# A change to a kernel

A Trainium2 kernel in Tile for eight cores. Each change is traced through the code before it is run; then its result is given, and at the end why.

## The inputs

From the reference program:

~~~python
kernel_name = 'mk_cond_seq_d2_seqx_r4_29cc88'
~~~

The reference program's inputs, by name, type and shape, before any split over the cores:

~~~text
x: bfloat16 [2, 1024, 288]
cond_1152: bfloat16 [2, 288]
L0_cond_P: bfloat16 [288, 64]
L0_cond_W: bfloat16 [2016, 288]
L0_cond_b: bfloat16 [2016]
L1_cond_qkv_w: bfloat16 [288, 864]
L1_cond_qkv_b: bfloat16 [864]
L1_cond_proj_w: bfloat16 [288, 288]
L1_cond_proj_b: bfloat16 [288]
L1_cond_fc1_w: bfloat16 [288, 1152]
L1_cond_fc1_b: bfloat16 [1152]
L1_cond_fc2_w: bfloat16 [1152, 288]
L1_cond_fc2_b: bfloat16 [288]
L1_cond_ada_w: bfloat16 [288, 1728]
L1_cond_ada_b: bfloat16 [1728]
~~~

## The kernel

This version passes the check below. Parts that the changes do not touch are left out, as marked.

~~~python
import numpy as np
from concourse import mybir
import concourse.bass as bass
F32 = mybir.dt.float32
BF = mybir.dt.bfloat16
FH = mybir.dt.float16
FR = mybir.dt.float32r
OP = mybir.AluOpType
AF = mybir.ActivationFunctionType
AX = mybir.AxisListType
NSQ = 3
N_CHOL = 4
N_FAST = 7
N_SWEEP = 10
ADA = (0, 480, 960, 1248)
BIG = 2.0 ** 100
SHIFT = 20.0
SCALE = 18 ** -0.5
LN_SET = "natural_log_exp_and_others"
GELU_SET = "gelu_and_others"
FLIM = 6 * 128 - 0.5
def input_shard_spec():
    return {"x": ("core_a", None, None), "cond_1152": ("core_a", None)}
def _pack(parts, dtype=np.float32):
    off, cols = {}, 0
    for k, v in parts.items():
        off[k] = (cols, v.shape[0], v.shape[1])
        cols += v.shape[1]
    arr = np.zeros((max(v.shape[0] for v in parts.values()), cols), np.float32)
    for k, v in parts.items():
        o, r, w = off[k]
        arr[:r, o:o + w] = v
    return arr, off
def _consts():
    i = np.arange(64)
    eye = np.eye(64)
    up = (i[None, :] > i[:, None]).astype(np.float64)
    a = {"i3": 3.0 * eye, "im3": -3.0 * eye, "ident": eye, "negI": -eye, "mchol": -(up + 0.5 * eye),
         "negM1": -up, "mhI": -0.5 * eye, "i5": 5.0 * eye}
    iu, ju = np.triu_indices(64, 1)
    st = np.concatenate([eye, eye], 0)
    sel = np.zeros((128, 4))
    sel[np.arange(4) * 32, np.arange(4)] = 1.0
    b = {"stk": st, "nstk": -st, "sel": sel}
    p = np.arange(128)
    perm1 = np.zeros((128, 128))
    r8, q, s = p // 16, (p // 4) % 4, p % 4
    perm1[p, q * 32 + s * 8 + r8] = 1.0
    permo = np.zeros((128, 128))
    g, h, t4 = p // 64, (p // 4) % 16, p % 4
    permo[p, h * 8 + g * 4 + t4] = 1.0
    mq = np.zeros((128, 64))
    mk = np.zeros((128, 64))
    tt = np.arange(64) % 4
    for qq in range(4):
# ... lines 56 to 59 left out
        mk[32 * qq + 4] = -BIG
    c = {"identb": np.eye(128), "perm1": perm1,
         "permo": permo, "mq": mq, "mk": mk}
    n = np.arange(64)
    hot = np.stack([iu.reshape(126, 16, 1) == n, ju.reshape(126, 16, 1) == n], 1).astype(np.float16)
    return _pack(a), _pack(b), _pack(c), hot.reshape(126, 2048)
def kernel(tc, ins, outs):
    import ml_dtypes
    nc = tc.nc
    V, S, G, T = nc.vector, nc.scalar, nc.gpsimd, nc.tensor
# ... lines 70 to 76 left out
    with tc.sbuf_pool(name="sb", bufs=1) as sp, tc.sbuf_pool(name="wk", bufs=3) as wk, \
            tc.psum_pool(name="pp", bufs=1) as pp:
        def ps(tag, shape, dt=F32, bufs=1):
            return pp.tile(list(shape), dt, tag=tag, name=tag + "t", bufs=bufs)
        def small(shape, dt=F32):
            return pp.tile(list(shape), dt, tag="s", name="st", bufs=2)
# ... lines 83 to 85 left out
        Pt = sp.tile([96, 3, 64], BF, name="Pt")
        dma(Pt[:], ins["L0_cond_P"][:, :].rearrange("(c p) d -> p c d", p=96))
        ca = sp.tile([64, a_arr.shape[1]], F32, name="ca")
        dma2(ca[:], adram[:, :])
        cc_ = sp.tile([96, 3], BF, name="cc_")
        dma(cc_[:], ins["cond_1152"][0, :].rearrange("(c p) -> p c", p=96))
        cstc = sp.tile([128, c_arr.shape[1]], BF, name="cstc")
        dma2(cstc[:], cdram[:, :])
        cb = sp.tile([128, b_arr.shape[1]], F32, name="cb")
# ... lines 95 to 98 left out
        xA = sp.tile([128, 2, 288], BF, name="xA")
        dma(xA[:], x0.rearrange("(j k p) f -> j p k f", j=4, k=2)[bass.ds(j, 1)].rearrange("o p k f -> (o p) k f"))
        Wt = sp.tile([126, 16, 288], BF, name="Wt")
        wsrc = ins["L0_cond_W"][:, :].rearrange("(p i) f -> p i f", i=16)
        dma(Wt[:, 0:8, :], wsrc[:, 0:8, :])
        aw = sp.tile([96, 3, 1728], BF, name="aw")
# ... lines 105 to 107 left out
        ab = sp.tile([1, 1728], BF, name="ab")
        dma(ab[:], ins["L1_cond_ada_b"][:].unsqueeze(0))
        dma(Wt[:, 8:16, :], wsrc[:, 8:16, :])
        bt = sp.tile([126, 16], BF, name="bt")
        dma(bt[:], ins["L0_cond_b"][:].rearrange("(p i) -> p i", i=16))
        W16 = sp.tile([96, 3, 896], FH, name="W16")
        G.memset(W16[:, :, 864:896], 0.0)
        mIJ = sp.tile([126, 2, 16, 64], FH, name="mIJ")
        dma(mIJ[:].rearrange("p a i n -> p (a i n)"), hdram[:, :])
        qkb = sp.tile([65, 864], BF, name="qkb")
        dma(qkb[64:65, :], ins["L1_cond_qkv_b"][:].unsqueeze(0))
        xB = sp.tile([128, 2, 288], BF, name="xB")
        xbv = x0.rearrange("(h j rh t) f -> j rh h t f", h=16, j=4, rh=2, t=8)
        for rh in range(2):
            dma(xB[:, rh, :], xbv[bass.ds(j, 1), rh].rearrange("o h t f -> (o h) t f"))
        pw = sp.tile([96, 3, 288], BF, name="pw")
        dma(pw[:], ins["L1_cond_proj_w"][:, :].rearrange("(c p) n -> p c n", p=96))
        rows = sp.tile([1, 2, 288], BF, name="rows")
        dma(rows[:, 0, :], ins["L1_cond_proj_b"][:].unsqueeze(0))
        dma(rows[:, 1, :], ins["L1_cond_fc2_b"][:].unsqueeze(0))
        f2 = sp.tile([128, 9, 288], BF, name="f2")
        dma(f2[:], ins["L1_cond_fc2_w"][:, :].rearrange("(m p) n -> p m n", p=128))
        f1 = sp.tile([97, 3, 1152], BF, name="f1")
        dma(f1[0:96], ins["L1_cond_fc1_w"][:, :].rearrange("(c p) n -> p c n", p=96))
        dma(f1[96:97, 2, :], ins["L1_cond_fc1_b"][:].unsqueeze(0))
        def CA(name):
            o, r, w = a_off[name]
            return ca[0:r, o:o + w]
        def CC(name):
            o, r, w = c_off[name]
            return cstc[0:r, o:o + w]
        cbr = sp.tile([128, 132], FR, name="cbr")
        stk, nstk = cbr[:, 0:64], cbr[:, 64:128]
        sel = sp.tile([128, 4], FH, name="sel")
        selb = sp.tile([128, 2, 128], FH, name="selb")
        identb, perm1, permo = CC("identb"), CC("perm1"), CC("permo")
        mq, mk = CC("mq"), CC("mk")
        ident64 = CA("ident")
        def const(val, name, shape=(128, 1), dt=F32, eng=V):
            t_ = sp.tile(list(shape), dt, name=name)
            eng.memset(t_[:], val)
            return t_
        car = sp.tile([64, 4, 64], FR, name="car")
        i3r, im3r, identr, negIr = (car[:, k, :] for k in range(4))
        sil = sp.tile([126, 288], F32, name="sil")
        dg = sp.tile([96, 3, 96], FR, name="dg")
        onesb = const(1.0, "onesb", (128, 128), BF)
        onesr = sp.tile([96, 128], FR, name="onesr")
# ... lines 156 to 163 left out
        def tl(shape, dt, name):
            if name not in cache:
                cache[name] = sp.tile(list(shape), dt, name=name)
            return cache[name]
# ... lines 168 to 172 left out
        Tq = sp.tile([65, 896], FH, name="Tq")
        G.memset(Tq[:, 864:896], 0.0)
        d0 = sp.tile([64, 65], F32, name="d0")
        dn = d0[:, 64:65]
        XT = sp.tile([64, 64], F32, name="XT")
        XTb = sp.tile([64, 64], FH, name="XTb")
        PTf = sp.tile([64, 64], F32, name="PTf")
        dcol = sp.tile([64, 1], F32, name="dcol")
        adT = sp.tile([96, 18], F32, name="adT")
        EXT = sp.tile([64, 1153], FH, name="EXT")
        G0 = sp.tile([64, 1153], FH, name="G0")
        RTI = sp.tile([64, 64], F32, name="RTI")
        xAT = sp.tile([96, 3, 256], BF, name="xAT")
        xBT = sp.tile([96, 3, 256], BF, name="xBT")
        xcT = sp.tile([96, 3, 256], FH, name="xcT")
        sumx = sp.tile([128, 320], F32, name="sumx")
        msq = sp.tile([128, 320], F32, name="msq")
        zt = sp.tile([64, 512], FH, name="zt")
        gate = sp.tile([128, 2, 288], F32, name="gate")
        grow = sp.tile([1, 2, 288], BF, name="grow")
        S.copy(car[:].rearrange("p a b -> p (a b)"), ca[:, 0:256])
        def chain():
            P2 = sp.tile([96, 3, 64], BF, name="P2")
            V.tensor_tensor(P2[:], Pt[:], Pt[:], OP.mult)
            g = small([64, 64])
            for c in range(3):
                T.matmul(g[:], Pt[:, c, :], Pt[:, c, :], start=(c == 0), stop=(c == 2))
            gn = small([64, 65])
            for c in range(3):
# ... lines 202 to 207 left out
            Gn = tl([64, 64], F32, "Gn")
            V.scalar_tensor_tensor(Gn[:], g[:], dn, d0[:, 0:64], OP.mult, OP.mult)
            mch, im3 = CA("mchol"), CA("im3")
            St_ = sp.tile([64, 64], FR, name="St_")
            V.tensor_tensor(St_[:], Gn[:], im3, OP.add)
            TX = wk.tile([64, 128], FR, name="TX")
# ... lines 214 to 216 left out
            for it in range(N_CHOL):
                FT = wk.tile([64, 64], FR, name="FT")
                V.tensor_tensor(FT[:], St, mch, OP.mult)
                if it < N_CHOL - 1:
                    if it > 0:
                        Smt = wk.tile([64, 64], FR, name="Sm")
                        V.tensor_copy(Smt[:], St)
                        Sm = Smt[:]
                        TXn = wk.tile([64, 128], FR, name="TX")
                        V.tensor_copy(TXn[:, 64:128], sp2[:, 64:128])
                        TX = TXn
                    tp = small([64, 64])
                    T.matmul(tp[:], i3r, FT[:], start=True, stop=False)
                    T.matmul(tp[:], Sm, FT[:], start=False, stop=True)
                    sp2 = small([64, 128])
                    T.matmul(sp2[:, 0:64], im3r, identr, start=True, stop=False, skip_group_check=True)
                    yield 0.13, 0.11, 0
                    V.tensor_copy(TX[:, 0:64], tp[:])
                    T.matmul(sp2[:], FT[:], TX[:], start=False, stop=True, skip_group_check=True)
                    St = sp2[:, 0:64]
                    yield (0.4, 0.11, 0.06) if it < N_CHOL - 2 else (0.27, 0.06, 0)
                else:
                    TX = wk.tile([64, 128], FR, name="TX")
# ... lines 240 to 243 left out
            XT0 = sp.tile([64, 64], F32, name="XT0")
# ... lines 245 to 251 left out
            YX = sp.tile([64, 128], F32, name="YX")
# ... lines 253 to 260 left out
            V.tensor_copy(XT[:], xt[:])
            G.tensor_copy(XTb[:], XT[:])
            done.add("xt")
            q1 = small([64, 128])
# ... lines 265 to 268 left out
            QQ = tl([64, 128], F32, "QQ")
            V.scalar_tensor_tensor(QQ[:, 0:64], q1[:, 0:64], 0.5, CA("mhI"), OP.mult, OP.add)
            V.tensor_scalar(QQ[:, 64:128], q1[:, 64:128], 0.5, None, OP.mult)
            QQr = sp.tile([64, 128], FR, name="QQr")
# ... lines 273 to 277 left out
            for it in range(N_SWEEP + 1):
# ... lines 279 to 282 left out
                mp = wk.tile([64, 1], F32, name="mp")
                junk = wk.tile([64, 64], F32, name="junk")
# ... lines 285 to 287 left out
                uh = wk.tile([64, 1], F32, name="uh")
                V.scalar_tensor_tensor(uh[:], mp[:], -0.5, mp[:], OP.is_ge, OP.add)
                Uo = wk.tile([64, 64], dt_, name="Uo" + "er"[fast])
                V.tensor_tensor(Uo[:], rs[:, 0:64], negM1, OP.mult)
                rec = wk.tile([64, 1], F32, name="rec")
                V.reciprocal(rec[:], uh[:])
                LT = wk.tile([64, 64], dt_, name="LT" + "er"[fast])
# ... lines 295 to 298 left out
                if it + 1 < N_SWEEP:
                    rsn = small([64, 128])
                    nf = it + 1 < N_FAST
                    T.matmul(rsn[:], negIr if nf else negI, QQr[:] if nf else QQ[:], start=True, stop=False)
            V.tensor_scalar(dcol[:], mp[:], -0.5, 2.0, OP.is_ge, OP.mult)
            V.tensor_scalar(dcol[:], dcol[:], -1.0, None, OP.add)
            mpe = tl([64, 1], F32, "mpe")
            G.tensor_copy(mpe[:], mp[:])
            rse = tl([64, 128], F32, "rse")
            S.copy(rse[:], rs[:])
        def D(pe=0.0, ops=(), tags="", hold=False, dep=True):
            return pe, [(o[0], float(o[1:])) for o in ops], tags, hold, dep
        zrs, xcfs, done = [], [], set()
        def wait(*names):
            return names
        def th_p():
            yield D(0.3, ["A.2", "A.38"], "M")
            ptp = ps("M", (64, 288), BF)
            for c in range(3):
                T.transpose(ptp[:, 96 * c:96 * c + 96], Pt[:, c, :], identb[0:96, 0:96])
            S.activation(PTf[:], ptp[:, 0:64], AF.Copy, scale=dn)
            S.activation(EXT[:, 864:1152], ptp[:], AF.Copy, scale=dn)
            yield D(0.2, ["A.1", "G.5"], "E")
            pmp = ps("E", (96, 65))
            for c in range(3):
                T.matmul(pmp[:, 0:64], onesb[0:96, 0:96], Pt[:, c, :], start=(c == 0), stop=(c == 2))
            pm = sp.tile([96, 64], F32, name="pm")
            S.activation(pm[:], pmp[:, 0:64], AF.Copy, scale=1.0 / 288)
            G.tensor_tensor(Pc[:], Pt[:], pm[:].unsqueeze(1).broadcast_to([96, 3, 64]), OP.subtract)
            yield D(0.2, ["A.14"], "E")
            cs = ps("E", (64, 1))
            for c in range(3):
                T.matmul(cs[:], Pt[:, c, :], onesb[0:96, 0:1], start=(c == 0), stop=(c == 2))
            S.activation(EXT[:, 1152:1153], cs[:], AF.Copy, scale=dn)
        Pc = sp.tile([96, 3, 64], F32, name="Pc")
        sc = sp.tile([96, 3, 3], F32, name="sc")
        cTb = sp.tile([96, 3], BF, name="cTb")
        cT = sc[:, 2, :]
        vI = sp.tile([126, 16, 64], FH, name="vI")
        vt = sp.tile([126, 16], F32, name="vt")
        VD = (1, 3, 5, 7, 9, 11, 13, 15)
        VP = (0, 2, 4, 6, 8, 10, 12, 14)
        def th_s():
# ... lines 342 to 346 left out
            yield D(0, ["D.37"])
            V.tensor_tensor(dg[:], identb[0:96, 0:96].unsqueeze(1).broadcast_to([96, 3, 96]), cT.unsqueeze(2).broadcast_to([96, 3, 96]), OP.mult)
            yield D(0.26, ["A.3"], "K")
            sib = ps("K", (126, 288))
# ... lines 351 to 353 left out
        def th_dve():
            yield wait("sil")
            for i in VD:
                yield D(0, ["D.37"], dep=False)
                pv = wk.tile([126, 288], BF, name="pv")
                V.scalar_tensor_tensor(pv[:], Wt[:, i, :], 1.0, sil[:], OP.mult, OP.mult, accum_out=vt[:, i:i + 1])
            done.add("vd")
        def th_pool():
            yield wait("sil")
            for i in VP:
                yield D(0, ["G.7", "A.43"], dep=(i == VP[-1]))
                pr = wk.tile([126, 288], F32, name="pr")
                G.tensor_tensor(pr[:], Wt[:, i, :], sil[:], OP.mult)
                pj_ = wk.tile([126, 288], BF, name="pj_")
                S.activation(pj_[:], pr[:], AF.Copy, accum_out=vt[:, i:i + 1])
            done.add("vp")
        def th_e():
            yield wait("vd", "vp")
            yield D(0, ["G.23"])
            G.tensor_copy(cbr[:], cb[:])
# ... lines 374 to 376 left out
            for k in range(2):
                q4 = slice(4 * k, 4 * k + 4)
                yield D(0, ["G.57"], dep=False)
                G.tensor_tensor(vI[:, q4, :], mIJ[:, 0, q4, :], vt[:, q4].unsqueeze(2).broadcast_to([126, 4, 64]), OP.mult)
            yield wait("vi")
            yield D(0.22, [], "E", True, False)
            Aps = ps("E", (128, 64))
# ... lines 384 to 396 left out
            B1 = sp.tile([64, 64], FR, name="B1")
# ... lines 398 to 401 left out
            B2 = sp.tile([64, 64], FR, name="B2")
# ... lines 403 to 407 left out
            B3 = sp.tile([64, 64], FR, name="B3")
            B4 = tl([64, 64], FR, "B4")
            B4s = sp.tile([64, 64], FR, name="B4s")
# ... lines 411 to 413 left out
            pl = sp.tile([64, 4, 64], FR, name="pl")
# ... lines 415 to 425 left out
            eos = sp.tile([64, 128], F32, name="eos")
            S.copy(eos[:], eo[:])
            RR = wk.tile([64, 2, 64], FR, name="RR")
            G.tensor_tensor(RR[:, 0, :], eos[:, 0:64], eos[:, 64:128], OP.add)
            G.tensor_tensor(RR[:, 1, :], eos[:, 0:64], eos[:, 64:128], OP.subtract)
            for k in range(NSQ):
# ... lines 432 to 436 left out
                if k < NSQ - 1:
                    RR = wk.tile([64, 2, 64], FR, name="RR")
# ... lines 439 to 442 left out
        def th_vi():
            yield wait("vt")
            for k in range(4):
                yield D(0, ["A.28"])
                for i in (8 + 2 * k, 9 + 2 * k):
                    S.activation(vI[:, i, :], mIJ[:, 0, i, :], AF.Copy, scale=vt[:, i:i + 1])
            done.add("vi")
        xsq = sp.tile([96, 3, 256], BF, name="xsq")
        def sums(src, dst):
            sm = ps("M", (128, 320))
            for c in range(3):
                if c:
                    yield D(0.27, ["A.32"] if c == 2 else [], "M", c < 2, c == 2)
                for q in range(4):
                    T.matmul(sm[32 * q:32 * q + 32, 0:64], onesb[0:96, 0:32], src[:, c, 64 * q:64 * q + 64],
                             start=(c == 0), stop=False, skip_group_check=True)
                T.matmul(sm[:, 64:320], onesb[0:96, 0:128], src[:, c, :], start=False, stop=(c == 2), skip_group_check=True)
            S.activation(dst[:], sm[:], AF.Copy, scale=1.0 / 288)
        def th_x():
            yield D(0.22, ["A.26"], "Q", True, False)
            tp = ps("Q", (96, 4, 256))
            for c in range(3):
                for k in range(2):
                    T.matmul(tp[:, 2 * c % 3, :].rearrange("p (q k n) -> p k q n", q=4, k=2)[:, k], xA[:, k, 96 * c:96 * c + 96], perm1, start=True, stop=True)
                S.copy(xAT[:, c, :], tp[:, 2 * c % 3, :])
                if c < 2:
                    yield D(0.22, ["A.26"], "Q", c < 1, True)
            done.add("xat")
            yield D(0.27, [], "M", True, False)
            yield from sums(xAT, sumx)
            xcf = sp.tile([96, 3, 256], F32, name="xcf")
            for c in range(3):
                yield D(0, ["D.34"] if c == 1 else ["G.65"], dep=(c == 2))
                (V if c == 1 else G).tensor_tensor(xcf[:, c, :], xAT[:, c, :], sumx[0:96, 64:320], OP.subtract)
            xcfs.append(xcf)
            done.add("xc")
        def th_z():
            yield wait("xat")
            yield D(0.22, [], "Q", True, False)
            zp = ps("Q", (64, 256))
            for c in range(3):
                if c:
                    yield D(0.22, ["A.36"] if c == 2 else [], "Q", c < 2, c == 2)
                T.matmul(zp[:], Pt[:, c, :], xAT[:, c, :], start=(c == 0), stop=(c == 2))
            zr = sp.tile([64, 256], FH, name="zr")
            S.activation(zr[:], zp[:], AF.Copy, scale=dn)
            zrs.append(zr)
            done.add("zr")
        def th_sq():
            yield wait("xct")
            for c in range(3):
                yield D(0, ["A.26"])
                S.activation(xsq[:, c, :], xAT[:, c, :], AF.Square)
            yield D(0.27, [], "M", True, False)
            yield from sums(xsq, msq)
            done.add("sq")
        shc = sp.tile([96, 3], F32, name="shc")
        adr = sp.tile([128, 480], FH, name="adr")
        def th_a():
            yield wait("c")
            yield D(0, ["A.1"])
            S.copy(sel[:], cb[:, 128:132])
            ar = ps("E", (128, 480))
            for c in range(4):
                for hf in range(2):
                    end = c == 3 and hf == 1
                    yield D(0.27, ["A.5"] if end else [], "E", not end, end)
                    for n in range(4):
                        lhs = cTb[:, c:c + 1].broadcast_to([96, 32]) if c < 3 else onesb[0:1, 0:32]
                        c0 = ADA[n] + 240 * hf
                        rhs = aw[:, c, c0:c0 + 240] if c < 3 else ab[:, c0:c0 + 240]
                        T.matmul(ar[32 * n:32 * n + 32, 240 * hf:240 * hf + 240], lhs, rhs, start=(c == 0 and hf == 0), stop=(c == 3),
                                 skip_group_check=True)
            S.copy(adr[:], ar[:])
            done.add("adr")
            yield wait("xc")
            ks = (3, 4, 5, 0, 1, 2, 9, 10, 11, 12, 13, 14)
            yield D(0.6, ["A1.4"], "M")
            ac_ = ps("M", (96, 18, 2))
            for k in ks:
                n = k // 5 if k < 13 else 3
                c0 = 96 * k - ADA[n]
                T.matmul(ac_[:, k, :], adr[:, c0:c0 + 96], sel[:, n:n + 1].broadcast_to([128, 2]),
                         start=True, stop=True, skip_group_check=True)
            one = onesf[0:96]
# ... lines 528 to 532 left out
            S.activation(adT[:, 12:15], ac_[:, 12:15, 0], AF.Identity, bias=one)
            done.add("xct")
            yield D(0, ["G.6"])
            Pcm = sp.tile([96, 3, 65], FH, name="Pcm")
            G.tensor_tensor(Pcm[:, :, 0:64], Pc[:], adT[:, 3:6].unsqueeze(2).broadcast_to([96, 3, 64]), OP.mult)
            G.tensor_copy(Pcm[:, :, 64], adT[:, 0:3])
            for a in range(3):
# ... lines 540 to 545 left out
                yield D(0.25, ["A.68"], "M", False, False)
                T.matmul(pwp[:], identb[64:65, 0:65], qkb[64:65, 288 * a:288 * a + 288], start=False, stop=True)
                S.activation(EXT[:, 288 * a:288 * a + 288], pwp[0:64, :], AF.Copy, scale=dn)
                S.copy(Tq[64:65, 288 * a:288 * a + 288], pwp[64:65, :])
                done.add("ext%d" % a)
            done.add("a")
        def th_g():
            yield wait("xt", "zr")
            yield D(0.21, ["A.26"], "M")
            z2 = ps("M", (64, 256))
            T.matmul(z2[:], XTb[:], zrs[0][:], start=True, stop=True)
            S.copy(zt[:, 0:256], z2[:])
            for o, w in ((1152, 1), (864, 288), (0, 288), (288, 288), (576, 288)):
                if o < 864:
                    yield wait("ext%d" % (o // 288))
                yield D(0.02 + 0.24 * w / 288, ["A.37"], "M")
                xe = ps("M", (64, 288))
                T.matmul(xe[:, 0:w], XTb[:], EXT[:, o:o + w], start=True, stop=True)
                S.copy(G0[:, o:o + w], xe[:, 0:w])
            done.add("g")
        accs = [None] * 3
        def th_acc(a):
            yield wait(*(["xct", "sil", "zr"] + ["e", "a", "g", "gate", "sq"] * (a == 2)))
            for h in range(16):
                yield D(0.08, [], ("Q", "K", "EM")[a], True, False)
                if h == 0:
                    accs[a] = [ps("QK"[a], (128, 1024))[:]] if a < 2 else [ps("E", (128, 512))[:], ps("M", (128, 512))[:]]
                o = 18 * (16 * a + h)
                d = accs[a][0][:, 64 * h:64 * h + 64] if a < 2 else accs[a][h // 8][:, 64 * (h % 8):64 * (h % 8) + 64]
                for c in range(3):
                    if c:
# ... lines 577 to 580 left out
        def th_gate():
            yield wait("adr")
            for k, n, c0 in ((0, 1, 576), (1, 3, 1440)):
                yield D(0, ["G.3"])
                G.tensor_copy(selb[:, k, :], cb[:, 128 + n:129 + n].broadcast_to([128, 128]))
                yield D(0.24, ["A.37"], "E")
                gp = ps("E", (128, 288))
                T.matmul(gp[:], selb[:, k, :], adr[:, c0 - ADA[n]:c0 - ADA[n] + 288], start=True, stop=True)
                S.copy(gate[:, k, :], gp[:])
            done.add("gate")
        def th_fold():
            yield wait("gate", "e")
            yield D(0, ["G1.8"])
            G.tensor_tensor(pw[:], pw[:], gate[0:96, 0:1, :].broadcast_to([96, 3, 288]), OP.mult)
            yield D(0, ["G1.2"])
            G.tensor_tensor(grow[:], rows[:], gate[0:1], OP.mult)
            for m in range(0, 9, 3):
                yield D(0, ["G1.8"])
                G.tensor_tensor(f2[:, m:m + 3], f2[:, m:m + 3], gate[:, 1:2, :].broadcast_to([128, 3, 288]), OP.mult)
        import itertools
        sched = tc.manual_schedule(engines={mybir.EngineType.PE, mybir.EngineType.DVE, mybir.EngineType.Activation, mybir.EngineType.Pool})
        sched.__enter__()
        HOP, SLACK = 0.2, 0.1
# ... lines 604 to 606 left out
        class Th:
            def __init__(self, name, gen, start):
                self.name, self.gen, self.ready, self.names = name, gen, start, ()
                self.step()
            def step(self):
                self.d = next(self.gen, None)
                while self.d is not None and isinstance(self.d[0], str):
                    self.names, self.d = self.d, next(self.gen, None)
                if self.d is None:
                    threads.remove(self) if self in threads else None
# ... lines 617 to 680 left out
        with tc.high_priority():
            cd = next(ch)
        cr = 4.2
        plog = []
        while True:
# ... lines 686 to 691 left out
            with tc.high_priority():
                cd = next(ch, None)
            if cd is None:
                break
# ... lines 696 to 700 left out
        FAR = 1.0e6
        fill(FAR, FAR, FAR, ("e",))
        print("planned", plog, {n: round(t, 1) for n, t in when.items()}, "left", [th.name for th in threads], free)
        def leftover(name):
            th = ([t_ for t_ in threads if t_.name == name] + [None])[0]
            while th is not None and th.d is not None:
                p = th.plan()
                assert p is not None, name
                th.run(p)
                yield
        RTD = sp.tile([64, 64], FH, name="RTD")
        V.tensor_scalar(RTD[:], RTI[:], dcol[:], None, OP.mult)
        zD = tl([65, 512], FH, "zD")
        V.tensor_scalar(zD[0:64, 0:256], zt[:, 0:256], dcol[:], None, OP.mult)
        for _ in range(6):
            fill(FAR, FAR, free["P"] + 0.1, ("k1", "sq", "g"))
        t0 = small([64, 1])
        T.matmul(t0[:], RTD[:], G0[:, 1152:1153], start=True, stop=True)
        Tm = sp.tile([64, 1], FH, name="Tm")
        V.tensor_copy(Tm[:], t0[:])
        for _ in range(6):
            fill(FAR, FAR, free["P"] + 0.1, ("k1", "sq", "g"))
        mps = small([128, 320])
        for q in range(4):
            T.matmul(mps[32 * q:32 * q + 32, 0:64], Tm[:].broadcast_to([64, 32]), zD[0:64, 64 * q:64 * q + 64],
                     start=True, stop=False, skip_group_check=True)
        T.matmul(mps[:, 64:320], Tm[:].broadcast_to([64, 128]), zD[0:64, 0:256], start=False, stop=True, skip_group_check=True)
        mean = sp.tile([128, 320], F32, name="mean")
        V.scalar_tensor_tensor(mean[:], mps[:], 1.0 / 288, sumx[:], OP.mult, OP.add)
        m2 = sp.tile([128, 320], F32, name="m2")
        V.tensor_tensor(m2[:], mean[:], mean[:], OP.mult)
        fill(FAR, FAR, FAR, ("sq", "g", "a", "k0", "k1"))
        sched.__exit__(None, None, None)
        sched = tc.manual_schedule(engines={mybir.EngineType.PE})
        sched.__enter__()
        var = sp.tile([128, 320], F32, name="var")
        V.tensor_tensor(var[:], msq[:], m2[:], OP.subtract)
        V.tensor_scalar(var[:], var[:], 0.0, None, OP.max)
        lnv = sp.tile([128, 320], F32, name="lnv")
        S.activation(lnv[:], var[:], AF.Ln, bias=eps[:])
        S.activation(zD[64:65, 0:256], lnv[64:65, 64:320], AF.Exp, scale=0.5)
        rst2 = sp.tile([128, 2, 64], F32, name="rst2")
        S.activation(rst2[:, 0, :], lnv[:, 0:64], AF.Exp, scale=-1.0, bias=lnsc[:])
        S.activation(rst2[:, 1, :], lnv[:, 0:64], AF.Exp, scale=-0.5)
        for n_ in ("gate", "fold"):
            for _ in leftover(n_):
                pass
        for a in range(2):
            t2 = small([64, 288])
            T.matmul(t2[:], RTD[:], G0[:, 288 * a:288 * a + 288], start=True, stop=True)
            S.copy(Tq[0:64, 288 * a:288 * a + 288], t2[:])
        zrb = tl([64, 256], FH, "zrb")
        for rh in range(2):
            tp = small([96, 3, 128])
            for c in range(3):
                T.matmul(tp[:, c, :], xB[:, rh, 96 * c:96 * c + 96], identb, start=True, stop=True)
            V.tensor_copy(xBT[:, :, 128 * rh:128 * rh + 128], tp[:])
        vacc = leftover("v")
        for _ in itertools.islice(vacc, 24):
            pass
        t2 = small([64, 288])
        T.matmul(t2[:], RTD[:], G0[:, 576:864], start=True, stop=True)
        S.copy(Tq[0:64, 576:864], t2[:])
        zp = small([64, 256])
        for c in range(3):
            T.matmul(zp[:], Pt[:, c, :], xBT[:, c, :], start=(c == 0), stop=(c == 2))
        V.tensor_scalar(zrb[:], zp[:], dn, None, OP.mult)
        Tx = sp.tile([64, 288], FH, name="Tx")
        t2 = small([64, 288])
        T.matmul(t2[:], RTD[:], G0[:, 864:1152], start=True, stop=True)
        S.copy(Tx[:], t2[:])
        z2 = small([64, 256])
        T.matmul(z2[:], XTb[:], zrb[:], start=True, stop=True)
        V.tensor_copy(zt[:, 256:512], z2[:])
        G.tensor_tensor(zD[0:64, 256:512], zt[:, 256:512], dcol[:].broadcast_to([64, 256]), OP.mult)
        def correct(a):
            for h in range(16):
                o = 18 * (16 * a + h)
                d = accs[a][0][:, 64 * h:64 * h + 64] if a < 2 else accs[a][h // 8][:, 64 * (h % 8):64 * (h % 8) + 64]
                for q in range(4):
                    T.matmul(d[32 * q:32 * q + 32, :], Tq[:, o:o + 32], zD[:, 64 * q:64 * q + 64],
                             start=False, stop=True, skip_group_check=True)
        qT = sp.tile([128, 2, 8, 16, 4], FH, name="qT")
        kT = sp.tile([128, 2, 8, 16, 4], FH, name="kT")
        vT = sp.tile([128, 2, 8, 16, 4], BF, name="vT")
        qo, ko, vo = [t_[:].rearrange("p r b h t -> p r h b t") for t_ in (qT, kT, vT)]
        def rb(i, rh, n=16):
            return rst2[:, i, 32 * rh:32 * rh + 32].rearrange("p (b t) -> p b t", b=8).unsqueeze(1).broadcast_to([128, n, 8, 4])
        def av(t_, n):
            return t_.rearrange("p (h r b t) -> p r h b t", h=n, r=2, b=8)
        correct(0)
        correct(1)
        for rh in range(2):
            V.tensor_tensor(qo[:, rh], av(accs[0][0], 16)[:, rh], rb(0, rh), OP.mult)
            S.copy(ko[:, rh], av(accs[1][0], 16)[:, rh])
        for _ in vacc:
            pass
        correct(2)
        for hh in range(2):
            for rh in range(2):
                V.tensor_tensor(vo[:, rh, 8 * hh:8 * hh + 8], av(accs[2][hh], 8)[:, rh], rb(1, rh, 8), OP.mult)
        def blk(t, q, rh, b, n):
            return t[32 * q:32 * q + n, rh, b].rearrange("p h t -> p (h t)")
        sc_ = [ps("Q", (128, 1024)), ps("K", (128, 1024))]
        for q in range(4):
            bank = sc_[q // 2][:, 512 * (q % 2):512 * (q % 2) + 512]
            for g_ in range(2):
                T.matmul(bank[64 * g_:64 * g_ + 64, :], mk[32 * q:32 * q + 5, :], mq[32 * q:32 * q + 5, :].unsqueeze(1).broadcast_to([5, 8, 64]),
                         start=True, stop=False, skip_group_check=True)
        Pe = sp.tile([128, 2, 4, 4, 64], BF, name="Pe")
        for rh in range(2):
            for q in range(4):
                bank = sc_[q // 2][:, 512 * (q % 2):512 * (q % 2) + 512]
                for s in range(4):
                    for g_ in range(2):
                        o = bank[64 * g_:64 * g_ + 64, 256 * rh + 64 * s:256 * rh + 64 * s + 64]
                        T.matmul(o, blk(kT, q, rh, 2 * s + g_, 18), blk(qT, q, rh, 2 * s + g_, 18), start=False, stop=True, skip_group_check=True)
            for k in range(2):
                S.activation(Pe[:, rh, 2 * k:2 * k + 2].rearrange("p q s n -> p q (s n)"),
                             sc_[k][:].rearrange("p (q r n) -> p r q n", q=2, r=2)[:, rh], AF.Exp, bias=shift[:])
        gdm = sp.tile([1, 1], F32, name="gdm")
        S.activation(gdm[:], Pe[0:1, 1, 3, 3, 63:64], AF.Gelu)
        for q in range(4):
            vp = ps("EM"[q % 2], (128, 160), BF)
            for rh in range(2):
                for s in range(4):
                    for g_ in range(2):
                        b = 4 * rh + s
                        T.transpose(vp[64 * g_:64 * g_ + 64, 20 * b:20 * b + 18], blk(vT, q, rh, 2 * s + g_, 18),
                                    identb[32 * q:32 * q + 18, 32 * q:32 * q + 18])
            V.tensor_copy(Vt[:, :, q, :, 0:18], vp[:].rearrange("p (r s d) -> p r s d", r=2, s=4)[:, :, :, 0:18])
        sched.__exit__(None, None, None)
        On = sp.tile([128, 2, 16, 18], BF, name="On")
        mine = sp.tile([128, 2, 288], BF, name="mine")
        x2 = sp.tile([128, 2, 288], F32, name="x2")
        every = sp.tile([128, 2, 8, 288], BF, name="every")
        def half(rh):
            pj = ps("QK"[rh], (128, 288))
            T.matmul(pj[:], zD[0:64, 256 + 128 * rh:256 + 128 * rh + 128], Tx[:], start=True, stop=False)
            T.matmul(pj[:], onesb[0:1, :], grow[:, 0, :], start=False, stop=False)
            rden = tl([128, 2, 16], F32, "rden")[:, rh]
            for g_ in range(2):
                pv_ = ps("EM"[g_], (128, 320))
                for q in range(4):
                    for s in range(4):
                        c0 = 20 * (4 * q + s)
                        T.matmul(pv_[64 * g_:64 * g_ + 64, c0:c0 + 19], Pe[64 * g_:64 * g_ + 64, rh, q, s, :], Vt[64 * g_:64 * g_ + 64, rh, q, s, 0:19],
                                 start=True, stop=True, skip_group_check=True)
                ov_ = pv_[64 * g_:64 * g_ + 64, :].rearrange("p (b d) -> p b d", b=16)
                V.reciprocal(rden[64 * g_:64 * g_ + 64, :], ov_[:, :, 18])
                V.tensor_tensor(On[64 * g_:64 * g_ + 64, rh], ov_[:, :, 0:18],
                                rden[64 * g_:64 * g_ + 64, :].unsqueeze(2).broadcast_to([64, 16, 18]), OP.mult)
            yield
            otp = small([96, 384])
            onr = On[:, rh].rearrange("p b d -> p (b d)")
            for c in range(3):
                T.matmul(otp[:, 128 * c:128 * c + 128], onr[:, 96 * c:96 * c + 96], permo, start=True, stop=True)
            OT = tl([96, 384], BF, "OT%d" % rh)
            S.copy(OT[:], otp[:])
            for c in range(3):
                T.matmul(pj[:], OT[:, 128 * c:128 * c + 128], pw[:, c, :], start=False, stop=(c == 2))
            V.tensor_tensor(x2[:, rh, :], pj[:], xB[:, rh, :], OP.add)
            yield
            st = tl([128, 6], F32, "st%d" % rh)
# ... lines 865 to 873 left out
            for c in range(3):
                T.transpose(htp[:, 128 * c:128 * c + 128], xh[:, 96 * c:96 * c + 96], identb)
            for c in range(3):
                V.tensor_scalar(xhT[0:96, rh, c, :], htp[:, 128 * c:128 * c + 128], adT[:, 12 + c:13 + c], adT[:, 9 + c:10 + c], OP.mult, OP.add)
# ... lines 878 to 894 left out
        def checks():
            negI, negM1 = CA("negI"), CA("negM1")
            rs = rse
            for it in range(3):
                mp = wk.tile([64, 1], F32, name="mp")
                junk = wk.tile([64, 64], F32, name="junk")
# ... lines 901 to 903 left out
                uh = wk.tile([64, 1], F32, name="uh")
                V.scalar_tensor_tensor(uh[:], mp[:], -0.5, mp[:], OP.is_ge, OP.add)
                Uo = wk.tile([64, 64], F32, name="Uoe")
                V.tensor_tensor(Uo[:], rs[:, 0:64], negM1, OP.mult)
                rec = wk.tile([64, 1], F32, name="rec")
                V.reciprocal(rec[:], uh[:])
                LT = wk.tile([64, 64], F32, name="LTe")
# ... lines 911 to 920 left out
            G.tensor_scalar(ck[:, 2:3], ck[:, 2:3], 0.5, None, OP.subtract)
            G.tensor_tensor(ck[:, 2:3], ck[:, 2:3], dcol[:], OP.mult)
            G.tensor_scalar(good[0:64, 2:3], ck[:, 2:3], 0.0, None, OP.is_ge)
            fe = tl([64, 64], F32, "fe")
            G.tensor_tensor(fe[:], FTe_[:], ident64, OP.subtract)
            junk = wk.tile([64, 64], F32, name="junk")
            V.scalar_tensor_tensor(junk[:], fe[:], 1.0, fe[:], OP.mult, OP.mult, accum_out=ck[:, 0:1])
            G.tensor_scalar(good[0:64, 0:1], ck[:, 0:1], 1e-3, None, OP.is_le)
            junk = wk.tile([64, 64], F32, name="junk")
# ... lines 930 to 933 left out
        def exact_path():
# ... lines 935 to 939 left out
            M = tl([64, 128], F32, "Mel")
            co = tl([64, 4], F32, "coel")
            jk = tl([64, 64], F32, "jkel")
            def eliminate(w, signs):
                with tc.For_i(0, 64, 1) as k:
                    k1 = bass.ds(k, 1)
                    rb_ = small([64, 128])
                    ek = tl([64, 64], F32, "ekel")
                    G.tensor_copy(ek[:], ident64[:, k1].broadcast_to([64, 64]))
                    T.matmul(rb_[:, 0:w], ek[:], M[:, 0:w], start=True, stop=True)
                    rw = tl([64, 128], F32, "rwel")
# ... lines 951 to 959 left out
            def pivots():
                V.scalar_tensor_tensor(jk[:], M[:, 0:64], 1.0, ident64, OP.mult, OP.mult, accum_out=co[:, 0:1])
            X1, X2, X2T, Yx = (tl([64, 64], F32, n_) for n_ in ("X1el", "X2el", "X2T", "Yel"))
            def mm(dst, lhsT, rhs):
                o = small([64, 128])
                T.matmul(o[:, 0:64], lhsT, rhs, start=True, stop=True)
                S.copy(dst, o[:, 0:64])
# ... lines 967 to 979 left out
            mm(XT[:], X1[:], X2T[:])
            G.tensor_copy(XTb[:], XT[:])
            mm(M[:, 0:64], PTf[:], XT[:])
            eliminate(64, True)
            pivots()
            V.tensor_scalar(dcol[:], co[:, 0:1], 0.0, 2.0, OP.is_ge, OP.mult)
            V.tensor_scalar(dcol[:], dcol[:], -1.0, None, OP.add)
            nsq = 12
            Uf = tl([128, 64], F32, "Uf")
# ... lines 989 to 1009 left out
            RF = tl([64, 2, 64], F32, "RF")
# ... lines 1011 to 1017 left out
            V.tensor_tensor(RTI[:], RF[:, 1, :], ident64, OP.subtract)
            for zr_, o in ((zrs[0], 0), (cache["zrb"], 256)):
                z2 = small([64, 256])
                T.matmul(z2[:], XTb[:], zr_[:], start=True, stop=True)
                S.copy(zt[:, o:o + 256], z2[:])
            for o, w in ((0, 288), (288, 288), (576, 288), (864, 288), (1152, 1)):
                xe = small([64, 288])
                T.matmul(xe[:, 0:w], XTb[:], EXT[:, o:o + w], start=True, stop=True)
                S.copy(G0[:, o:o + w], xe[:, 0:w])
            V.tensor_scalar(RTD[:], RTI[:], dcol[:], None, OP.mult)
            G.tensor_tensor(zD[0:64, :], zt[:], dcol[:].broadcast_to([64, 512]), OP.mult)
            t0 = small([64, 1])
            T.matmul(t0[:], RTD[:], G0[:, 1152:1153], start=True, stop=True)
            V.tensor_copy(Tm[:], t0[:])
            for a in range(4):
                t2 = small([64, 288])
                T.matmul(t2[:], RTD[:], G0[:, 288 * a:288 * a + 288], start=True, stop=True)
                S.copy(Tq[0:64, 288 * a:288 * a + 288] if a < 3 else Tx[:], t2[:])
            mps = small([128, 320])
            for q in range(4):
                T.matmul(mps[32 * q:32 * q + 32, 0:64], Tm[:].broadcast_to([64, 32]), zD[0:64, 64 * q:64 * q + 64],
                         start=True, stop=False, skip_group_check=True)
            T.matmul(mps[:, 64:320], Tm[:].broadcast_to([64, 128]), zD[0:64, 0:256], start=False, stop=True, skip_group_check=True)
            V.scalar_tensor_tensor(mean[:], mps[:], 1.0 / 288, sumx[:], OP.mult, OP.add)
            G.tensor_tensor(m2[:], mean[:], mean[:], OP.mult)
            G.tensor_tensor(var[:], msq[:], m2[:], OP.subtract)
            V.tensor_scalar(var[:], var[:], 0.0, None, OP.max)
            S.activation(lnv[:], var[:], AF.Ln, bias=eps[:])
            S.activation(zD[64:65, 0:256], lnv[64:65, 64:320], AF.Exp, scale=0.5)
            S.activation(rst2[:, 0, :], lnv[:, 0:64], AF.Exp, scale=-1.0, bias=lnsc[:])
            S.activation(rst2[:, 1, :], lnv[:, 0:64], AF.Exp, scale=-0.5)
            for a in range(3):
                dst, sc1 = (qT, kT, vT)[a], (0, None, 1)[a]
                qf = tl([128, 16, 64], F32, "qf")
                with tc.For_i(0, 16, 1) as h:
                    d = small([128, 64])
                    o = bass.ds(h * 18 + 288 * a, 32)
                    wh, th_ = tl([96, 3, 32], FH, "whx"), tl([65, 32], FH, "thx")
                    G.tensor_copy(wh[:], W16[:, :, o])
                    G.tensor_copy(th_[:], Tq[:, o])
                    for q in range(4):
                        for c in range(3):
                            T.matmul(d[32 * q:32 * q + 32, :], wh[:, c, :], xcT[:, c, 64 * q:64 * q + 64],
                                     start=(c == 0), stop=False, skip_group_check=True)
                        T.matmul(d[32 * q:32 * q + 32, :], th_[:], zD[:, 64 * q:64 * q + 64],
                                 start=False, stop=True, skip_group_check=True)
                    S.copy(qf[:, bass.ds(h, 1), :].rearrange("p o n -> p (o n)"), d[:])
                for rh in range(2):
                    src = qf[:].rearrange("p h (r b t) -> p r h b t", r=2, b=8)[:, rh]
                    to = (qo, ko, vo)[a][:, rh]
                    if sc1 is None:
                        S.copy(to, src)
                    else:
                        V.tensor_tensor(to, src, rb(sc1, rh), OP.mult)
            Sf = tl([128, 4, 512], F32, "Sf")
            mx = tl([128, 4, 8], F32, "mxs")
            for q in range(4):
                bank = small([128, 512])
                for g_ in range(2):
                    T.matmul(bank[64 * g_:64 * g_ + 64, :], mq[32 * q:32 * q + 5, :], mk[32 * q:32 * q + 5, :].unsqueeze(1).broadcast_to([5, 8, 64]),
                             start=True, stop=False, skip_group_check=True)
                for rh in range(2):
# ... lines 1080 to 1084 left out
                V.tensor_tensor(Sf[:, q, :].rearrange("p (b n) -> p b n", b=8), bank[:].rearrange("p (b n) -> p b n", b=8),
                                mx[:, q, :].unsqueeze(2).broadcast_to([128, 8, 64]), OP.subtract)
            Pn = tl([128, 4, 512], BF, "Pn")
            S.activation(Pn[:].rearrange("p q n -> p (q n)"), Sf[:].rearrange("p q n -> p (q n)"), AF.Exp)
            S.activation(gdm[:], Pn[0:1, 0, 0:1], AF.Gelu)
            for q in range(4):
                for rh in range(2):
                    pt_ = small([128, 256])
                    for s in range(4):
                        for g_ in range(2):
                            p0 = 64 * g_
                            T.matmul(pt_[p0:p0 + 64, 64 * s:64 * s + 64], Pn[p0:p0 + 64, q, 256 * rh + 64 * s:256 * rh + 64 * s + 64],
                                     identb[p0:p0 + 64, p0:p0 + 64], start=True, stop=True, skip_group_check=True)
                    S.copy(Pe[:, rh, q].rearrange("p s n -> p (s n)"), pt_[:])
                vp = ps("EM"[q % 2], (128, 160), BF)
                for rh in range(2):
                    for s in range(4):
                        for g_ in range(2):
                            b = 4 * rh + s
                            T.transpose(vp[64 * g_:64 * g_ + 64, 20 * b:20 * b + 18], blk(vT, q, rh, 2 * s + g_, 18),
                                        identb[32 * q:32 * q + 18, 32 * q:32 * q + 18])
                S.copy(Vt[:, :, q, :, 0:18], vp[:].rearrange("p (r s d) -> p r s d", r=2, s=4)[:, :, :, 0:18])
            for h_ in (half(0), half(1)):
# ... lines 1108 to 1123 left out
        flag = sp.tile([1, 1], mybir.dt.int32, name="flag")
# ... lines 1125 to 1140 left out
        for rh in range(2):
# ... lines 1142 to 1144 left out
~~~

## The check

Each version is built for the chip and then run in the instruction-level simulator with its race detector on. The run must end, and the outputs must be finite and agree with the reference within bounds. A version can fail by a data race, a semaphore race, a deadlock, NaN or inf, wrong values, a read of memory that it has not written, or a refusal by the build. The simulator fills memory that was never written with NaN and refuses most reads of bytes that still belong to an earlier tile. Tile gives a tile its slot at its first write; tiles of one tag take their slots in the order in which the code first writes them, while other ready work may be reordered; a deadlock over slots is found when the kernel is built.

## Change 1, to the kernel above

~~~diff
--- before.py
+++ after.py
@@ -19,6 +19,7 @@
 LN_SET = "natural_log_exp_and_others"
 GELU_SET = "gelu_and_others"
 FLIM = 6 * 128 - 0.5
+V_EARLY, V_MID = 24, 16
 def input_shard_spec():
     return {"x": ("core_a", None, None), "cond_1152": ("core_a", None)}
 def _pack(parts, dtype=np.float32):
@@ -489,7 +490,7 @@
             zrs.append(zr)
             done.add("zr")
         def th_sq():
-            yield wait("xct")
+            yield wait("xc")
             for c in range(3):
                 yield D(0, ["A.26"])
                 S.activation(xsq[:, c, :], xAT[:, c, :], AF.Square)
@@ -745,34 +746,35 @@
         for n_ in ("gate", "fold"):
             for _ in leftover(n_):
                 pass
-        for a in range(2):
+        for a in range(3):
             t2 = small([64, 288])
             T.matmul(t2[:], RTD[:], G0[:, 288 * a:288 * a + 288], start=True, stop=True)
             S.copy(Tq[0:64, 288 * a:288 * a + 288], t2[:])
-        zrb = tl([64, 256], FH, "zrb")
-        for rh in range(2):
-            tp = small([96, 3, 128])
-            for c in range(3):
-                T.matmul(tp[:, c, :], xB[:, rh, 96 * c:96 * c + 96], identb, start=True, stop=True)
-            V.tensor_copy(xBT[:, :, 128 * rh:128 * rh + 128], tp[:])
         vacc = leftover("v")
-        for _ in itertools.islice(vacc, 24):
+        for _ in itertools.islice(vacc, V_EARLY):
             pass
-        t2 = small([64, 288])
-        T.matmul(t2[:], RTD[:], G0[:, 576:864], start=True, stop=True)
-        S.copy(Tq[0:64, 576:864], t2[:])
-        zp = small([64, 256])
-        for c in range(3):
-            T.matmul(zp[:], Pt[:, c, :], xBT[:, c, :], start=(c == 0), stop=(c == 2))
-        V.tensor_scalar(zrb[:], zp[:], dn, None, OP.mult)
+        def side():
+            for rh in range(2):
+                tp = small([96, 3, 128])
+                for c in range(3):
+                    T.matmul(tp[:, c, :], xB[:, rh, 96 * c:96 * c + 96], identb, start=True, stop=True)
+                V.tensor_copy(xBT[:, :, 128 * rh:128 * rh + 128], tp[:])
+            t2 = small([64, 288])
+            T.matmul(t2[:], RTD[:], G0[:, 864:1152], start=True, stop=True)
+            V.tensor_copy(Tx[:], t2[:])
+            yield
+            zp = small([64, 256])
+            for c in range(3):
+                T.matmul(zp[:], Pt[:, c, :], xBT[:, c, :], start=(c == 0), stop=(c == 2))
+            zrb = tl([64, 256], FH, "zrb")
+            V.tensor_scalar(zrb[:], zp[:], dn, None, OP.mult)
+            yield
+            z2 = small([64, 256])
+            T.matmul(z2[:], XTb[:], zrb[:], start=True, stop=True)
+            V.tensor_tensor(zD[0:64, 256:512], z2[:], dcol[:].broadcast_to([64, 256]), OP.mult)
+            yield
         Tx = sp.tile([64, 288], FH, name="Tx")
-        t2 = small([64, 288])
-        T.matmul(t2[:], RTD[:], G0[:, 864:1152], start=True, stop=True)
-        S.copy(Tx[:], t2[:])
-        z2 = small([64, 256])
-        T.matmul(z2[:], XTb[:], zrb[:], start=True, stop=True)
-        V.tensor_copy(zt[:, 256:512], z2[:])
-        G.tensor_tensor(zD[0:64, 256:512], zt[:, 256:512], dcol[:].broadcast_to([64, 256]), OP.mult)
+        sd = side()
         def correct(a):
             for h in range(16):
                 o = 18 * (16 * a + h)
@@ -793,12 +795,8 @@
         for rh in range(2):
             V.tensor_tensor(qo[:, rh], av(accs[0][0], 16)[:, rh], rb(0, rh), OP.mult)
             S.copy(ko[:, rh], av(accs[1][0], 16)[:, rh])
-        for _ in vacc:
+        for _ in itertools.islice(vacc, V_MID):
             pass
-        correct(2)
-        for hh in range(2):
-            for rh in range(2):
-                V.tensor_tensor(vo[:, rh, 8 * hh:8 * hh + 8], av(accs[2][hh], 8)[:, rh], rb(1, rh, 8), OP.mult)
         def blk(t, q, rh, b, n):
             return t[32 * q:32 * q + n, rh, b].rearrange("p h t -> p (h t)")
         sc_ = [ps("Q", (128, 1024)), ps("K", (128, 1024))]
@@ -818,6 +816,13 @@
             for k in range(2):
                 S.activation(Pe[:, rh, 2 * k:2 * k + 2].rearrange("p q s n -> p q (s n)"),
                              sc_[k][:].rearrange("p (q r n) -> p r q n", q=2, r=2)[:, rh], AF.Exp, bias=shift[:])
+        for _ in vacc:
+            pass
+        correct(2)
+        for hh in range(2):
+            for rh in range(2):
+                V.tensor_tensor(vo[:, rh, 8 * hh:8 * hh + 8], av(accs[2][hh], 8)[:, rh], rb(1, rh, 8), OP.mult)
+        next(sd)
         gdm = sp.tile([1, 1], F32, name="gdm")
         S.activation(gdm[:], Pe[0:1, 1, 3, 3, 63:64], AF.Gelu)
         for q in range(4):
@@ -828,6 +833,8 @@
                         b = 4 * rh + s
                         T.transpose(vp[64 * g_:64 * g_ + 64, 20 * b:20 * b + 18], blk(vT, q, rh, 2 * s + g_, 18),
                                     identb[32 * q:32 * q + 18, 32 * q:32 * q + 18])
+            if q < 2:
+                next(sd)
             V.tensor_copy(Vt[:, :, q, :, 0:18], vp[:].rearrange("p (r s d) -> p r s d", r=2, s=4)[:, :, :, 0:18])
         sched.__exit__(None, None, None)
         On = sp.tile([128, 2, 16, 18], BF, name="On")
~~~

### Trace

1. The diff, hunk by hunk.
   - Constants `V_EARLY, V_MID = 24, 16`.
   - `th_sq` waits on "xc" instead of "xct".
   - The `t2` loop runs for a = 0..2, so `Tq[0:64, 576:864]` is filled there.
   - The xB transposes, the Tx product, `zp`/`zrb` and `z2` move into the generator `side()`, using tag "s" (2 slots). Tx is copied by V. `zD[0:64, 256:512]` is written by V straight from `z2`, so `zt[:, 256:512]` is no longer written there.
   - After the q and k copies only 16 more steps of `vacc` run. The rest, `correct(2)` and the `vo` products follow the scores and Exp (tags "E", "M").
   - `next(sd)` comes once before the Gelu and once for each of q = 0, 1.

2. `th_sq`: does it read anything that only "xct" guaranteed? Its body is `S.activation(xsq[:, c, :], xAT[:, c, :], AF.Square)` followed by `sums(xsq, msq)`. xAT is written by `S.copy(xAT[:, c, :], ...)` for c = 0, 1, 2 before `done.add("xat")`, and `th_x` adds "xc" later in the same thread, after `sums(xAT, sumx)`. All three slices are therefore traced before "xc". Neither adT nor xcT is read.

3. Can the earlier start of `th_sq` tangle tag "M", which has one slot? `sums` takes "M" with hold True at c = 0, keeps it at c = 1, and gives it up at c = 2 with hold False. Inside that span it waits on no named event and asks for no second tag. `th_a` now wakes at the same event and asks for "M" for `ac_`; it holds nothing there, since its last "E" step had `not end` False. Either may go first and the other follows. `plan` and `fill` are left out; on the printed lines there is no hold-and-wait pair. `th_acc(2)` still waits for "sq", "a", "g", "gate" and "e" before taking "EM".

4. The a = 2 pass of `t2`: is G0[:, 576:864] ready? `th_g` writes it from EXT as its last item, and `fill(FAR, FAR, FAR, ("sq", "g", "a", "k0", "k1"))` stands before this loop, as it does for a = 0 and 1. Three tiles go through two "s" slots: the third waits for the first `S.copy`, which depends only on its own matmul. No cycle arises.
   - The window `Tq[:, o:o + 32]` at a = 1, h = 15 is o = 18*31 = 558, columns 558..589, reaching into a = 2's columns. They are now written before `correct(1)`. At a = 2, h = 15, o = 846 reads to 877; columns 864..895 were cleared by `G.memset(Tq[:, 864:896], 0.0)`. Row 64 comes from `th_a`. Every byte read has a writer.

5. Does `side()` run in full, with names bound? A generator runs nothing at `sd = side()`. Tx is assigned before that line. There are three yields and three `next(sd)` calls: one before `gdm`, one at q = 0, one at q = 1. No StopIteration arises.
   - First: `tp` is [96, 3, 128] fp32 = 1536 bytes, under a 2 KiB bank; two xBT copies cover columns 0..127 and 128..255; then `t2` and Tx. `t2` needs the first `tp` slot, freed by a V copy that depends on nothing else.
   - Second: `zp` reads all of xBT, just written; zrb is made by `tl` and written by V.
   - Third: `z2` reads XTb and zrb, then V writes `zD[0:64, 256:512]`.

   zrb, `t2`, `zp` and `z2` are locals of `side`. The printed outside use of zrb is `cache["zrb"]` in `exact_path`, which `tl` fills under the same key before that function's text.

6. Are the new operands legal? `V.tensor_copy(Tx[:], t2[:])` reads PSUM fp32 and writes fp16 to SBUF; the Trainium skill's PSUM page restricts narrow writes into PSUM, not into SBUF. `V.tensor_tensor(zD[0:64, 256:512], z2[:], dcol[:].broadcast_to([64, 256]), OP.mult)` has one input in PSUM and one in SBUF. That page says a second PSUM input would be read as zeros; there is only one. All operands start at partition 0. The product was previously rounded through zt's fp16; dcol is ±1 by `2.0` times a comparison minus 1, so the value is unchanged.

7. Who still reads `zt[:, 256:512]`? The first zD line reads `zt[:, 0:256]` only. `exact_path` reads all of zt, but after `for zr_, o in ((zrs[0], 0), (cache["zrb"], 256))` rewrites both halves. No printed reader is left stranded. Parts of `half` and `checks` are left out; they are not guessed at.

8. `vacc` split: do the accumulators survive the scores running in the middle? accs[2] sits in tags "E" and "M"; scores take `ps("Q")` and `ps("K")`, whose earlier tiles accs[0], accs[1] are last read by the `qo` and `ko` copies, traced before. PE's first mask matmul into each tag waits on the reads of that tag's earlier tile; they need only `correct(0)`, `correct(1)` and rst2, all earlier. Nothing printed between the first `vacc` steps and `correct(2)` writes "E" or "M", so no foreign start flag clears its bits. Live tiles hold different banks.
   - Counts: 16 heads at three c each suggests 48 steps, the yields inside `th_acc` being partly left out. 24 + 16 leaves the rest, and `for _ in vacc: pass` drains whatever remains, so the count does not decide correctness. `islice` takes exactly its number and drops none.

9. Is vT complete before its transposes? `correct(2)` and the four `vo` products cover hh = 0, 1 and rh = 0, 1, and precede the `vp` loop in the text. `vp` at q = 0 takes "E" once `accs[2][0]` has been read, at q = 1 "M". With PE in written order, the chain is PE `correct(2)`, V `vo`, PE transposes: no backward edge. At q = 2, "E" waits for the Vt copy of q = 0, which depends on transposes earlier on PE; V is not under the second manual schedule and the side copies wait only on earlier PE work.

10. Readers downstream: `half(rh)` multiplies `zD[0:64, 256 + 128 * rh: ...]` by Tx. Both are written by the end of q = 1, before any `half`. The mean and var lines read only columns 0..255. Row 64 of zD, used by `correct`, is written by Exp into 0:256, untouched. The scores read qT and kT, written by the copies directly ahead of them; vT is not read there.

11. Scalar engine: does moving work disturb the tables? The dropped `S.copy(Tx)` is a plain copy. The remaining order Exp then Gelu is as printed, the Gelu reading Pe, an output of the last Exp, so it cannot precede it. No new function is used.

12. Forecast: no fault found. The riskiest new access is `correct(2)` accumulating into "E" and "M" after the scores; it closes because the scores use only `ps("Q")` and `ps("K")`, and `vp` takes "E"/"M" after `vo`. The lesser risk is the unseen planner with `th_sq` released earlier, where the printed holds show no cycle. A pass is expected.

Verdict before the run: it passes the check (chance of passing: 88 in 100).

### Result

The version passed the check.

## Why change 1 passed

A near version read memory that it had not written, or went out of bounds:

~~~text
concourse.bass_interp.WorkerFailure: Worker process crashed during simulation: 1 (exit code 1), 2 (exit code 1), 3 (exit code 1), 4 (exit code 1), 5 (exit code 1), 6 (exit code 1), 7 (exit code 1), 8 (exit code 1)
Worker 1 raised RuntimeError: Attempt to read data for sbuf tensor Tq_177 (id: 40) accessed memory that's partially uninitialized
(The other workers' errors are in this exception's `raised`, and on stderr.)
~~~

From that version to this one:

~~~diff
--- before.py
+++ after.py
@@ -747,5 +747,5 @@
             for _ in leftover(n_):
                 pass
-        for a in range(2):
+        for a in range(3):
             t2 = small([64, 288])
             T.matmul(t2[:], RTD[:], G0[:, 288 * a:288 * a + 288], start=True, stop=True)
@@ -817,7 +817,4 @@
                 S.activation(Pe[:, rh, 2 * k:2 * k + 2].rearrange("p q s n -> p q (s n)"),
                              sc_[k][:].rearrange("p (q r n) -> p r q n", q=2, r=2)[:, rh], AF.Exp, bias=shift[:])
-        t2 = small([64, 288])
-        T.matmul(t2[:], RTD[:], G0[:, 576:864], start=True, stop=True)
-        V.tensor_copy(Tq[0:64, 576:864], t2[:])
         for _ in vacc:
             pass
~~~

The place that could most easily have broken is `correct(1)`. It multiplies by `Tq[:, o:o + 32]` with `o = 18 * (16 * a + h)`, a 32-column window for an 18-column head. At a = 1, h = 15 the window is columns 558 to 589, so it takes 576 to 589 from the third block. At h = 14 it ends at 571 and stays inside.

In this version `for a in range(3):` fills `Tq[0:64, 576:864]` before any `correct` call, so the window is whole. The last window at a = 2, columns 846 to 877, runs past the third block only onto the cleared columns from 864.

The near version kept `for a in range(2):` and wrote `Tq[0:64, 576:864]` only after the Exp, just before the last `vacc` steps. `correct(1)` then met rows 0 to 63 of columns 576 to 589 unwritten. Its message, a read of `Tq_177` that is "partially uninitialized", names the tensor but not the instruction; on the printed lines `correct(1)` at h = 15 is the only reader ahead of that write whose window reaches those columns. In the starting kernel the write of `Tq[0:64, 576:864]` stood ahead of `correct(0)`.

The deciding rule comes from the check as stated and the message: the bytes that a matmul takes as an operand must be written before they are read. The code's window width supplies the overlap.

On a chip. No chip run of this version is shown, and a pass in the simulator leaves that open.

The trace in hindsight. The forecast was right. Step 4 decided it: it computed the window 558 to 589 and noted that the third block is now written before `correct(1)`, the very bytes the near version lacked. Step 12 ranked another place, accumulating into "E" and "M" after the scores, as riskiest. The pass settles the doubt over tag "M" with `th_sq` released earlier. Step 3 rested partly on the left-out `plan` and `fill`, and step 8's 48 on left-out yields in `th_acc`, as both said.

To carry over. When a write to part of a buffer is moved later, work out the widest slice each earlier reader takes: a 32-column window over an 18-column head reaches into the next block at the last head.
